# A change to a kernel

A Trainium2 kernel in Tile for eight cores. Each change is traced through the code before it is run; then its result is given, and at the end why.

## The inputs

From the reference program:

~~~python
kernel_name = 'mk_prb_d1_jaxref_r8_edb984'
~~~

The reference program's inputs, by name, type and shape, before any split over the cores:

~~~text
L0_attn_x: bfloat16 [16, 256, 128]
L0_attn_w_qkv: bfloat16 [128, 384]
L0_attn_w_out: bfloat16 [128, 128]
L0_attn_b_out: bfloat16 [128]
L0_attn_proj: bfloat16 [16, 8, 32]
L0_ffn_router_w: bfloat16 [8, 128]
L0_ffn_router_b: bfloat16 [8]
L0_ffn_temperature: bfloat16 [1]
L0_ffn_wg: bfloat16 [8, 128, 256]
L0_ffn_wp: bfloat16 [8, 128, 256]
L0_ffn_wo: bfloat16 [8, 256, 128]
~~~

## The kernel

This version passes the check below.

~~~python
import ml_dtypes
import numpy as np
from concourse import mybir
from concourse.libnrt import PhysicalAddress, get_dma_mask_from_physical, logical_to_physical_core_id
BF = mybir.dt.bfloat16
F32 = mybir.dt.float32
U32 = mybir.dt.uint32
ALU = mybir.AluOpType
AF = mybir.ActivationFunctionType
AX = mybir.AxisListType
def input_shard_spec():
    return {"L0_attn_x": (("core_a", "core_b", "hbm"), None, None)}
def _consts():
    p = np.arange(128)
    ident = np.eye(128)
    center = np.eye(128) - 1.0 / 128
    ne = np.zeros((128, 4, 32))
    for r in range(128):
        if r % 32 < 4:
            ne[r, r % 4, :] = -1.0
    nek = np.zeros((128, 16, 32))
    for r in range(64):
        nek[r, r % 16, :] = -1.0
    hh = np.arange(4)
    m16 = (p[:, None] // 8 == np.arange(16)[None, :]).astype(float)
    mproj = ((p[:, None] // 8) % 4 == hh[None, :]).astype(float)
    own = (p[:, None] // 32 == hh[None, :]).astype(float)
    mkv = np.concatenate([np.repeat(own, 8, axis=1), own], axis=1)
    a = np.concatenate([ident, center, m16, mproj], axis=1)
    c = np.concatenate([mkv, ne.reshape(128, 128), nek.reshape(128, 512)], axis=1)
    return a.astype(ml_dtypes.bfloat16), c.astype(ml_dtypes.bfloat16)
def kernel(tc, ins, outs):
    nc = tc.nc
    out = outs[0]
    x = ins["L0_attn_x"]
    V, A, G, PE, SP = nc.vector, nc.scalar, nc.gpsimd, nc.tensor, nc.sync
    def mm(o, l, r, start):
        PE.matmul(o, lhsT=l, rhs=r, start=start, stop=True, skip_group_check=True)
    ca, cc_ = _consts()
    blob_a = nc.inline_tensor(ca, name="cbloba")
    blob_c = nc.inline_tensor(cc_, name="cblobc")
    identf = nc.inline_tensor(np.eye(128, dtype=np.float32), name="identf")
    with (
        tc.sbuf_pool(name="sb", bufs=1) as sb,
        tc.sbuf_pool(name="wk", bufs=4) as wk,
        tc.psum_pool(name="ps", bufs=7) as ps,
        tc.psum_pool(name="pt", bufs=1) as pt,
    ):
        recv = [sb.tile([128, 8, 256], BF, name=f"recv{b}") for b in range(2)]
        A.preload_act_table_set("natural_log_exp_and_others")
        with tc.collective(replica_groups=[list(range(8))], shared_outs=[r[:] for r in recv], sems=2) as cc:
            xt = sb.tile([128, 4, 128], BF, name="xt")
            SP.dma_start(out=xt[:].rearrange("p (b n) d -> p b (n d)", b=2),
                         in_=x.rearrange("b (p n) d -> p b (n d)", n=2))
            ca_t = sb.tile([128, 276], BF, name="ca")
            A.dma_start(out=ca_t[:], in_=blob_a[:])
            wqkv = sb.tile([128, 384], BF, name="wqkv")
            A.dma_start(out=wqkv[:], in_=ins["L0_attn_w_qkv"][:, :])
            wr8 = sb.tile([8, 128], BF, name="wr8")
            SP.dma_start(out=wr8[:], in_=ins["L0_ffn_router_w"][:, :])
            pd = sb.tile([128, 32], BF, name="pd")
            SP.dma_start(out=pd[:], in_=ins["L0_attn_proj"].rearrange("h j f -> (h j) f"))
            rb = sb.tile([128, 8], BF, name="rb")
            SP.dma_start(out=rb[:], in_=ins["L0_ffn_router_b"][:].unsqueeze(0).to_broadcast([128, 8]))
            tb = sb.tile([128, 1], BF, name="tb")
            SP.dma_start(out=tb[:], in_=ins["L0_ffn_temperature"][:].unsqueeze(0).to_broadcast([128, 1]))
            idf = sb.tile([128, 128], F32, name="idf")
            SP.dma_start(out=idf[:], in_=identf[:])
            wg = sb.tile([128, 8, 256], BF, name="wg")
            wp = sb.tile([128, 8, 256], BF, name="wp")
            wo = sb.tile([128, 8, 2, 128], BF, name="wo")
            SP.dma_start(out=wg[:, 0:4, :], in_=ins["L0_ffn_wg"][0:4].rearrange("e d f -> d e f"))
            cc_t = sb.tile([128, 676], BF, name="cct")
            SP.dma_start(out=cc_t[:], in_=blob_c[:])
            SP.dma_start(out=wg[:, 4:8, :], in_=ins["L0_ffn_wg"][4:8].rearrange("e d f -> d e f"))
            wout = sb.tile([128, 128], BF, name="wout")
            SP.dma_start(out=wout[:], in_=ins["L0_attn_w_out"][:, :])
            bo = sb.tile([1, 4, 128], BF, name="bo")
            SP.dma_start(out=bo[:], in_=ins["L0_attn_b_out"][:].unsqueeze(0).unsqueeze(0).to_broadcast([1, 4, 128]))
            for k in range(2):
                e4 = slice(4 * k, 4 * k + 4)
                SP.dma_start(out=wp[:, e4, :], in_=ins["L0_ffn_wp"][e4].rearrange("e d f -> d e f"))
                SP.dma_start(out=wo[:, e4], in_=ins["L0_ffn_wo"][e4].rearrange("e (p t) d -> p e (t d)", t=2)
                             .rearrange("p e (t d) -> p e t d", t=2))
            idb = ca_t[:, 0:128]
            cen = ca_t[:, 128:256]
            m16 = ca_t[:, 256:272]
            mproj = ca_t[:, 272:276]
            mkv = cc_t[:, 0:36]
            ne = cc_t[:, 36:164]
            nek = cc_t[:, 164:676]
            vo = sb.tile([128, 4, 4, 36], BF, name="vo")
            mqp = sb.tile([128, 4, 4, 32], BF, name="mqp")
            ones_b = sb.tile([128, 128], BF, name="ones_b")
            ones_f = sb.tile([128, 128], F32, name="ones_f")
            eps = sb.tile([128, 1], F32, name="eps")
            bfull = sb.tile([128, 16, 32], BF, name="bfull")
            pb = sb.tile([128, 4, 32], BF, name="pb")
            st = sb.tile([128, 4, 6], F32, name="st")
            mv = sb.tile([128, 4, 2], F32, name="mv")
            rstd = sb.tile([128, 4, 1], F32, name="rstd")
            wkh = sb.tile([128, 128], BF, name="wkh")
            wkl = sb.tile([128, 128], BF, name="wkl")
            xT = sb.tile([128, 512], BF, name="xT")
            xn = sb.tile([128, 4, 128], BF, name="xn")
            xnT = sb.tile([128, 512], BF, name="xnT")
            res = sb.tile([128, 4, 128], F32, name="res")
            rwT = sb.tile([128, 8], BF, name="rwT")
            rwh = sb.tile([128, 8], BF, name="rwh")
            rwl = sb.tile([128, 8], BF, name="rwl")
            it = sb.tile([128, 1], F32, name="it")
            Wh = sb.tile([128, 512], BF, name="Wh")
            Wl = sb.tile([128, 512], BF, name="Wl")
            qhi = sb.tile([128, 512], BF, name="qhi")
            mk = sb.tile([128, 4, 16], F32, name="mk")
            mkp = sb.tile([128, 4, 2, 16], BF, name="mkp")
            kvm = sb.tile([128, 8, 36], BF, name="kvm")
            mqT = sb.tile([128, 512], BF, name="mqT")
            gT = sb.tile([32, 128], BF, name="gT")
            kp = [sb.tile([128, 512], BF, name=f"kp{i}") for i in range(4)]
            qp = [sb.tile([128, 512], BF, name=f"qp{c}") for c in range(4)]
            rg = [sb.tile([128, 2, 256], BF, name=f"rg{u}") for u in range(16)]
            hh = [sb.tile([128, 2, 256], BF, name=f"h{u}") for u in range(16)]
            xg = [sb.tile([128, 2, 256], BF, name=f"xg{u}") for u in range(8)]
            fin = [sb.tile([128, 256], BF, name=f"fin{b}") for b in range(2)]
            def tile32(name):
                return sb.tile([128, 2, 2, 8], F32, name=name)
            def bank(name, dt=F32, n=512):
                return ps.tile([128, n], dt, name=name, tag="b")
            def zbank(name):
                return bank(name)
            def tiny(shape, name, dt=F32):
                return pt.tile(shape, dt, name=name, tag="t")
            def blk(i):
                return slice(128 * i, 128 * i + 128)
            def G_(u):
                b, e = divmod(u, 8)
                t = bank("gp")
                for f in range(2):
                    mm(t[:, 256 * f:256 * f + 256], wg[:, e, :].rearrange("p (m t) -> p t m", t=2)[:, f, :],
                       xnT[:, 256 * b:256 * b + 256], f == 0)
                A.activation(rg[u][:].rearrange("p f t -> p (f t)"), t[:], AF.Relu)
            POOL_X = (2, 4, 6)
            POOL_H = (3, 6, 9, 12)
            def XG(v, pool=None):
                pool = v in POOL_X if pool is None else pool
                b, e2 = divmod(v, 4)
                t = zbank("gb")
                for k in range(2):
                    for n in range(2):
                        j = n * 16 + b * 8 + 2 * e2 + k
                        mm(t[:, 256 * k + 128 * n:256 * k + 128 * n + 128],
                           idb[0:32, j:j + 1].to_broadcast([32, 128]), gT[:], k == 0 and n == 0)
                xx = xnT[:, 256 * b:256 * b + 256].unsqueeze(1).to_broadcast([128, 2, 256])
                if pool:
                    gs = wk.tile([128, 512], BF, name="gs")
                    A.copy(out=gs[:], in_=t[:])
                    G.tensor_tensor(out=xg[v][:], in0=gs[:].rearrange("p (k t) -> p k t", k=2), in1=xx, op=ALU.mult)
                else:
                    V.tensor_tensor(out=xg[v][:], in0=t[:].rearrange("p (k t) -> p k t", k=2), in1=xx, op=ALU.mult)
            def H(u):
                pool = u in POOL_H
                b, e = divmod(u, 8)
                t = zbank("pp")
                for f in range(2):
                    mm(t[:, 256 * f:256 * f + 256], wp[:, e, :].rearrange("p (m t) -> p t m", t=2)[:, f, :],
                       xg[u // 2][:, u % 2, :], f == 0)
                ho = hh[u][:].rearrange("p f t -> p (f t)")
                ro = rg[u][:].rearrange("p f t -> p (f t)")
                if pool:
                    pc = wk.tile([128, 512], BF, name="pc")
                    A.copy(out=pc[:], in_=t[:])
                    G.tensor_tensor(out=ho, in0=pc[:], in1=ro, op=ALU.mult)
                else:
                    V.tensor_tensor(out=ho, in0=t[:], in1=ro, op=ALU.mult)
            accs = []
            def O(u):
                b, e = divmod(u, 8)
                for f in range(2):
                    for n in range(2):
                        mm(accs[0][:, 128 * (2 * b + n):128 * (2 * b + n) + 128], hh[u][:, f, 128 * n:128 * n + 128], wo[:, e, f, :], False)
            def bc8(a):
                return a.unsqueeze(3).to_broadcast([128, 2, 2, 8])
            def bcn(a):
                return a.rearrange("p (b e) -> p b e", b=2).unsqueeze(1).to_broadcast([128, 2, 2, 8])
            def part1():
                V.memset(mqp[:], 0.0)
                V.memset(vo[:], 1.0)
                G.memset(eps[:], 1e-5)
                G.memset(ones_f[:], 1.0)
                G.memset(ones_b[:], 1.0)
                wb = [bank("warm")]
                zr = mqp[:].rearrange("p b c k -> p (b c k)")
                def warm(n, cols=512):
                    for _ in range(n):
                        mm(wb[0][:, 0:cols], zr[:, 0:128], zr[:, 0:cols], True)
                warm(5)
                xTp = bank("xTp", BF)
                for i in range(4):
                    PE.transpose(xTp[:, blk(i)], xt[:, i, :], idb)
                for i in range(4):
                    V.bn_stats(out=st[:, i, :], in_=xt[:, i, :])
                for i in range(4):
                    V.bn_aggr(out=mv[:, i, :], in_=st[:, i, :])
                A.copy(out=xT[:], in_=xTp[:])
                rwp = tiny([128, 8], "rwp")
                mm(rwp[:], wr8[:], idb[0:8, 0:8], True)
                V.tensor_copy(out=rwT[:], in_=rwp[:])
                warm(1, 256)
                wkt = bank("wkt", F32, 128)
                mm(wkt[:], wqkv[:, 128:256], cen, True)
                A.activation(rstd[:], mv[:, :, 1:2], AF.Ln, bias=eps[:])
                A.activation(rstd[:], rstd[:], AF.Exp, scale=-0.5)
                A.copy(out=wkh[:], in_=wkt[:])
                rwc = tiny([128, 8], "rwc")
                mm(rwc[:], cen, rwT[:], True)
                warm(1)
                V.tensor_copy(out=rwh[:], in_=rwc[:])
                V.tensor_tensor(out=rwl[:], in0=rwc[:], in1=rwh[:], op=ALU.subtract)
                V.tensor_tensor(out=wkl[:], in0=wkt[:], in1=wkh[:], op=ALU.subtract)
                G.tensor_tensor(out=bfull[:], in0=pd[:].unsqueeze(1).to_broadcast([128, 16, 32]),
                                in1=m16.unsqueeze(2).to_broadcast([128, 16, 32]), op=ALU.mult)
                G.tensor_tensor(out=pb[:], in0=pd[:].unsqueeze(1).to_broadcast([128, 4, 32]),
                                in1=mproj.unsqueeze(2).to_broadcast([128, 4, 32]), op=ALU.mult)
                sp = tiny([128, 2, 2, 8], "sp")
                for n in range(2):
                    for b in range(2):
                        mm(sp[:, n, b, :], xT[:, blk(2 * b + n)], rwh[:], n == 0 and b == 0)
                        mm(sp[:, n, b, :], xT[:, blk(2 * b + n)], rwl[:], False)
                for i in range(4):
                    V.tensor_scalar(out=xn[:, i, :], in0=xt[:, i, :], scalar1=mv[:, i, 0:1], scalar2=rstd[:, i, :],
                                    op0=ALU.subtract, op1=ALU.mult)
                Wp = bank("Wp")
                bf = bfull[:].rearrange("p h f -> p (h f)")
                mm(Wp[:], wkh[:], bf, True)
                mm(Wp[:], wkl[:], bf, False)
                warm(1)
                xnp = bank("xnp", BF)
                for i in range(4):
                    PE.transpose(xnp[:, blk(i)], xn[:, i, :], idb)
                A.copy(out=Wh[:], in_=Wp[:])
                A.copy(out=xnT[:], in_=xnp[:])
                S = tile32("S")
                rview = rstd[:].rearrange("p (b n) o -> p n (b o)", b=2)
                V.tensor_tensor(out=S[:], in0=sp[:], in1=bc8(rview), op=ALU.mult)
                V.tensor_scalar(out=it[:], in0=tb[:], scalar1=0.1, scalar2=None, op0=ALU.max)
                V.tensor_tensor(out=S[:], in0=S[:], in1=rb[:].unsqueeze(1).unsqueeze(1).to_broadcast([128, 2, 2, 8]),
                                op=ALU.add)
                V.reciprocal(it[:], it[:])
                mx = sb.tile([128, 2, 2], F32, name="mx")
                V.tensor_reduce(out=mx[:], in_=S[:], op=ALU.max, axis=AX.X)
                D = tile32("D")
                V.tensor_tensor(out=D[:], in0=S[:], in1=bc8(mx[:]), op=ALU.subtract)
                V.tensor_tensor(out=Wl[:], in0=Wp[:], in1=Wh[:], op=ALU.subtract)
                warm(1)
                cmT = tiny([16, 2, 128], "cmT")
                for n in range(2):
                    PE.transpose(cmT[:, n, :], D[:, n].rearrange("p b e -> p (b e)"), idf[:])
                E = tile32("E")
                A.activation(E[:], D[:], AF.Exp, scale=it[:])
                cmx = sb.tile([16, 1], BF, name="cmx")
                V.tensor_reduce(out=cmx[:], in_=cmT[:].rearrange("p n t -> p (n t)"), op=ALU.max, axis=AX.X)
                G.tensor_tensor(out=res[:], in0=xt[:], in1=xn[:], op=ALU.add)
                zk = {}
                def ZK(i):
                    z = bank("zk")
                    zk[i] = z
                    mm(z[:], xT[:, blk(i)], Wh[:], True)
                    mm(z[:], xT[:, blk(i)], Wl[:], False)
                def MK(i):
                    V.tensor_reduce(out=mk[:, i, :], in_=zk[i][:].rearrange("p (h f) -> p h f", h=16), op=ALU.max, axis=AX.X)
                rs = sb.tile([128, 2, 2], F32, name="rs")
                r = sb.tile([128, 2, 2], F32, name="r")
                rb16 = sb.tile([128, 2, 2], BF, name="rb16")
                Bb = sb.tile([128, 2, 2, 8], BF, name="Bb")
                wf = sb.tile([128, 2, 2, 8], F32, name="wf")
                ci = sb.tile([128, 16], F32, name="ci")
                B = tile32("B")
                def S_rows(src, last):
                    V.tensor_reduce(out=rs[:], in_=src[:], op=ALU.add, axis=AX.X)
                    with nc.allow_low_precision(reason="row factor of a sum over 256 rows"):
                        V.reciprocal(r[:] if last else rb16[:], rs[:])
                def S_w(t):
                    cs = tiny([128, 16], "cs")
                    if t == 2:
                        V.tensor_tensor(out=wf[:], in0=B[:], in1=bc8(r[:]), op=ALU.mult)
                        for n in range(2):
                            mm(cs[:], ones_f[:], wf[:, n].rearrange("p b e -> p (b e)"), n == 0)
                    else:
                        for n in range(2):
                            for b in range(2):
                                mm(cs[:, 8 * b:8 * b + 8], rb16[:, n, b:b + 1].to_broadcast([128, 128]), Bb[:, n, b, :],
                                   n == 0 and b == 0)
                    return cs
                def S_cols(cs):
                    V.reciprocal(ci[:], cs[:])
                    V.tensor_tensor(out=B[:], in0=B[:], in1=bcn(ci[:]), op=ALU.mult)
                def MKP(b):
                    i2 = slice(2 * b, 2 * b + 2)
                    V.tensor_copy(out=mkp[:, i2, 0, :], in_=mk[:, i2, :])
                    V.tensor_tensor(out=mkp[:, i2, 1, :], in0=mk[:, i2, :], in1=mkp[:, i2, 0, :], op=ALU.subtract)
                def MKT(b):
                    t = bank("mkTp", BF, 128)
                    PE.transpose(t[0:64, :], mkp[:, 2 * b:2 * b + 2].rearrange("p i k h -> p (i k h)"), idb)
                    s = sb.tile([64, 128], BF, name=f"mkT{b}")
                    A.copy(out=s[:], in_=t[0:64, :])
                    return s
                def KP(i, s):
                    r_ = slice(32 * (i % 2), 32 * (i % 2) + 32)
                    mm(zk[i][:], s[r_, :], nek[r_, :], False)
                    A.activation(kp[i][:], zk[i][:], AF.Exp, scale=rstd[:, i, :])
                pbf = pb[:].rearrange("p h f -> p (h f)")
                zq = {}
                def ZQ(cs_):
                    for c in cs_:
                        zq[c] = bank("zq")
                    for i in range(4):
                        for c in cs_:
                            q_ = slice(32 * c, 32 * c + 32)
                            mm(zq[c][:, blk(i)], qhi[q_, blk(i)], pbf[q_, :], i == 0)
                def MQ(c):
                    V.tensor_reduce(out=mqp[:, :, c, 0:4], in_=zq[c][:].rearrange("p (b h f) -> p b h f", b=4, h=4),
                                    op=ALU.max, axis=AX.X)
                qps = bank("qps")
                mm(qps[:], wqkv[:, 0:128], xnT[:], True)
                A.copy(out=qhi[:], in_=qps[:])
                M2 = tiny([128, 16], "M2")
                S_rows(E, False)
                ZK(0)
                mm(M2[:], cmx[:].to_broadcast([16, 128]), idb[0:16, 0:16], True)
                F = tile32("F")
                V.tensor_tensor(out=F[:], in0=D[:], in1=bcn(M2[:]), op=ALU.subtract)
                A.activation(Bb[:], F[:], AF.Exp, scale=it[:])
                A.activation(B[:], F[:], AF.Exp, scale=it[:])
                MK(0)
                ZK(1)
                cs = S_w(0)
                vps = bank("vps")
                for i in range(4):
                    mm(vps[:, blk(i)], xnT[:, blk(i)], wqkv[:, 256:384], i == 0)
                A.copy(out=vo[:, :, :, 0:32], in_=vps[:].rearrange("p (b c k) -> p b c k", b=4, c=4))
                S_cols(cs)
                G.tensor_copy(out=Bb[:], in_=B[:])
                S_rows(B, False)
                G_(0)
                ZK(2)
                G_(1)
                cs = S_w(1)
                MK(1)
                G_(2)
                S_cols(cs)
                MKP(0)
                S_rows(B, True)
                s0 = MKT(0)
                ZK(3)
                G_(3)
                cs = S_w(2)
                MK(2)
                KP(0, s0)
                KP(1, s0)
                MK(3)
                S_cols(cs)
                MKP(1)
                G_(4)
                s1 = MKT(1)
                G_(5)
                KP(2, s1)
                KP(3, s1)
                ZQ((0, 1))
                R = sb.tile([128, 2, 2], F32, name="R")
                m8 = tile32("m8")
                Z = tile32("Z")
                for n in range(2):
                    for b in range(2):
                        V.max(out=m8[:, n, b, :], in_=B[:, n, b, :])
                V.tensor_reduce(out=R[:], in_=B[:], op=ALU.add, axis=AX.X)
                s2 = sb.tile([128, 2, 2], F32, name="s2")
                V.tensor_tensor(out=s2[:], in0=m8[:, :, :, 0], in1=m8[:, :, :, 1], op=ALU.add)
                V.memset(m8[:, :, :, 2:8], -1.0)
                V.scalar_tensor_tensor(out=R[:], in0=rs[:], scalar=1e-8, in1=R[:], op0=ALU.mult, op1=ALU.add)
                for n in range(2):
                    for b in range(2):
                        V.match_replace(out=Z[:, n, b, :], in_to_replace=m8[:, n, b, :], in_values=B[:, n, b, :],
                                        imm_value=0.0)
                V.scalar_tensor_tensor(out=s2[:], in0=R[:], scalar=1e-8, in1=s2[:], op0=ALU.mult, op1=ALU.add)
                V.tensor_tensor(out=Z[:], in0=B[:], in1=Z[:], op=ALU.subtract)
                V.reciprocal(s2[:], s2[:])
                gg = sb.tile([128, 2, 2, 8], BF, name="gg")
                V.tensor_tensor(out=gg[:], in0=Z[:], in1=bc8(s2[:]), op=ALU.mult)
                MQ(0)
                gTp = tiny([32, 128], "gTp", BF)
                PE.transpose(gTp[:], gg[:].rearrange("p n b e -> p (n b e)"), idb)
                V.tensor_copy(out=gT[:], in_=gTp[:])
                G_(6)
                XG(0)
                MQ(1)
                ZQ((2, 3))
                XG(1)
                G_(7)
                kvp = bank("kvp", F32, 288)
                kv = kvp[:].rearrange("p (b c k) -> p b c k", b=2, c=4)
                for c in range(4):
                    for i in range(4):
                        mm(kv[:, i // 2, c, :], kp[i][:, blk(c)], vo[:, i, c, :], c == 0 and i == 0)
                MQ(2)
                H(0)
                MQ(3)
                V.tensor_tensor(out=kvm[:], in0=kvp[:].rearrange("p (g k) -> p g k", k=36),
                                in1=mkv.unsqueeze(1).to_broadcast([128, 8, 36]), op=ALU.mult)
                accs.append(bank("acc"))
                mm(accs[0][:], ones_b[0:1, :], bo[:].rearrange("p i d -> p (i d)"), True)
                H(1)
                mqTp = bank("mqTp", BF)
                for i in range(4):
                    PE.transpose(mqTp[:, blk(i)], mqp[:, i].rearrange("p c k -> p (c k)"), idb)
                A.copy(out=mqT[:], in_=mqTp[:])
                XG(2)
                def ZT(cs_):
                    z = {}
                    for c in cs_:
                        z[c] = bank("zT")
                        q_ = slice(32 * c, 32 * c + 32)
                        mm(z[c][:], pbf[q_, :], qhi[q_, :], True)
                    for c in cs_:
                        q_ = slice(32 * c, 32 * c + 32)
                        mm(z[c][:], ne[q_, :], mqT[q_, :], False)
                    for c in cs_:
                        A.activation(qp[c][:], z[c][:], AF.Exp)
                H(2)
                ZT((0, 1))
                O(0)
                XG(3)
                G_(8)
                H(3)
                ZT((2, 3))
                O(1)
                H(4)
                G_(9)
                XG(4)
                H(5)
                O(2)
                OUT1(0)
                G_(10)
                O(3)
                H(6)
                XG(5)
                O(4)
                H(7)
                OUT2(0)
                G_(11)
                O(5)
                OUT1(1)
                H(8)
                OUT3(0)
                O(6)
                O(7)
                FIN(0)
            def part2():
                G_(12)
                H(9)
                OUT2(1)
                XG(6)
                H(10)
                G_(13)
                O(8)
                OUT3(1)
                H(11)
                O(9)
                G_(14)
                XG(7)
                H(12)
                O(10)
                G_(15)
                H(13)
                O(11)
                H(14)
                O(12)
                H(15)
                O(13)
                O(14)
                O(15)
                FIN(1)
            ops = {}
            def OUT1(b):
                op = bank("op", F32, 288)
                ov = op[:].rearrange("p (n c k) -> p n c k", n=2, c=4)
                for n in range(2):
                    i = 2 * b + n
                    for c in range(4):
                        mm(ov[:, n, c, :], qp[c][:, blk(i)], kvm[:, 4 * b + c, :], n == 0 and c == 0)
                rd = wk.tile([128, 2, 4, 4], F32, name="rd")
                V.tensor_scalar(out=rd[:], in0=ov[:, :, :, 32:36], scalar1=1e-6, scalar2=None, op0=ALU.add)
                V.reciprocal(rd[:], rd[:])
                o = wk.tile([128, 2, 128], BF, name="o")
                for n in range(2):
                    V.tensor_tensor(out=o[:, n, :].rearrange("p (c h d) -> p c h d", c=4, h=4),
                                    in0=ov[:, n, :, 0:32].rearrange("p c (h d) -> p c h d", h=4),
                                    in1=rd[:, n].unsqueeze(3).to_broadcast([128, 4, 4, 8]), op=ALU.mult)
                ops[b] = o
            def OUT2(b):
                o = ops[b]
                oTp = bank("oTp", BF, 256)
                for n in range(2):
                    PE.transpose(oTp[:, blk(n)], o[:, n, :], idb)
                oT = wk.tile([128, 256], BF, name="oT")
                A.copy(out=oT[:], in_=oTp[:])
                ops[b] = oT
            def OUT3(b):
                for n in range(2):
                    mm(accs[0][:, 128 * (2 * b + n):128 * (2 * b + n) + 128], ops[b][:, blk(n)], wout[:], False)
            def FIN(b):
                V.tensor_tensor(out=fin[b][:], in0=accs[0][:, 256 * b:256 * b + 256],
                                in1=res[:, 2 * b:2 * b + 2, :].rearrange("p n d -> p (n d)"), op=ALU.add)
            ov = [out.rearrange("(r b) (p n) d -> b p r (n d)", b=2, n=2)[b] for b in range(2)]
            def send(b):
                for arm in tc.SwitchCoreId([mybir.EngineType.Pool], n=128):
                    r = arm.logical % 8
                    base = arm.logical - r
                    if r == 0:
                        if b == 0:
                            cc.wait_entry_barrier(synchronizes=[r_[:] for r_ in recv])
                        else:
                            inc = 0
                            for s in range(1, 8):
                                m = get_dma_mask_from_physical(
                                    logical_to_physical_core_id(base + s, arm.node_id_4), arm.pa.phys)
                                inc += bin(m).count("1")
                            for k in range(2):
                                cc.wait_inc(cc.sems[k], inc, acquire=[recv[k][:]])
                                G.dma_start(out=ov[k][:, 1:8], in_=recv[k][:, 1:8])
                    else:
                        dst = PhysicalAddress.from_phys(
                            logical_to_physical_core_id(base, arm.node_id_4), node_id=arm.node_id_4)
                        cc.remote_dma(
                            recv[b][:, r, :], fin[b][:], remote_sem=cc.sems[b], pid=dst.pnc, routing_id=dst.rid,
                            dma_engine_mask=get_dma_mask_from_physical(arm.pa.phys, dst.phys))
            with tc.manual_schedule():
                part1()
            SP.dma_start(out=ov[0][:, 0], in_=fin[0][:])
            send(0)
            with tc.manual_schedule():
                part2()
            SP.dma_start(out=ov[1][:, 0], in_=fin[1][:])
            send(1)
~~~

## The check

Each version is built for the chip and then run in the instruction-level simulator with its race detector on. The run must end, and the outputs must be finite and agree with the reference within bounds. A version can fail by a data race, a semaphore race, a deadlock, NaN or inf, wrong values, a read of memory that it has not written, or a refusal by the build. The simulator fills memory that was never written with NaN and refuses most reads of bytes that still belong to an earlier tile. Tile gives a tile its slot at its first write; tiles of one tag take their slots in the order in which the code first writes them, while other ready work may be reordered; a deadlock over slots is found when the kernel is built. The race detector takes semaphore waits and drains, with what follows from them, as order. Queue order serves between TensorE's matmuls and transposes, except in the row-tile case below; on another engine it does not order a compute instruction's write after an earlier compute instruction's read, whatever the distance. It also counts as data races, when nothing orders them, two engines on one PSUM bank and 32-partition quadrant, reads included; two matmuls from different row tiles of one tiling mode into one bank and quadrant; and two Pool instructions in which different Q7 cores both read or both write the same 16 partitions, the cores being counted from each operand's start partition. A wait on an engine's compute instruction covers its earlier compute instructions. Most reads of SBUF or PSUM bytes last written under another tensor's name are refused, padding included.

## Change 1, to the kernel above

~~~diff
--- before.py
+++ after.py
@@ -45,6 +45,7 @@
         tc.sbuf_pool(name="wk", bufs=4) as wk,
         tc.psum_pool(name="ps", bufs=7) as ps,
         tc.psum_pool(name="pt", bufs=1) as pt,
+        tc.psum_pool(name="pw", bufs=1) as pw,
     ):
         recv = [sb.tile([128, 8, 256], BF, name=f"recv{b}") for b in range(2)]
         A.preload_act_table_set("natural_log_exp_and_others")
@@ -140,8 +141,8 @@
                     mm(t[:, 256 * f:256 * f + 256], wg[:, e, :].rearrange("p (m t) -> p t m", t=2)[:, f, :],
                        xnT[:, 256 * b:256 * b + 256], f == 0)
                 A.activation(rg[u][:].rearrange("p f t -> p (f t)"), t[:], AF.Relu)
-            POOL_X = (2, 4, 6)
-            POOL_H = (3, 6, 9, 12)
+            POOL_X = (1, 3, 5, 7)
+            POOL_H = (1, 5, 9, 13)
             def XG(v, pool=None):
                 pool = v in POOL_X if pool is None else pool
                 b, e2 = divmod(v, 4)
@@ -189,12 +190,12 @@
                 G.memset(eps[:], 1e-5)
                 G.memset(ones_f[:], 1.0)
                 G.memset(ones_b[:], 1.0)
-                wb = [bank("warm")]
+                wb = pw.tile([128, 128], F32, name="warm")
                 zr = mqp[:].rearrange("p b c k -> p (b c k)")
-                def warm(n, cols=512):
+                def warm(n):
                     for _ in range(n):
-                        mm(wb[0][:, 0:cols], zr[:, 0:128], zr[:, 0:cols], True)
-                warm(5)
+                        mm(wb[:], zr[:, 0:128], zr[:, 0:128], True)
+                warm(20)
                 xTp = bank("xTp", BF)
                 for i in range(4):
                     PE.transpose(xTp[:, blk(i)], xt[:, i, :], idb)
@@ -206,7 +207,7 @@
                 rwp = tiny([128, 8], "rwp")
                 mm(rwp[:], wr8[:], idb[0:8, 0:8], True)
                 V.tensor_copy(out=rwT[:], in_=rwp[:])
-                warm(1, 256)
+                warm(2)
                 wkt = bank("wkt", F32, 128)
                 mm(wkt[:], wqkv[:, 128:256], cen, True)
                 A.activation(rstd[:], mv[:, :, 1:2], AF.Ln, bias=eps[:])
@@ -214,7 +215,7 @@
                 A.copy(out=wkh[:], in_=wkt[:])
                 rwc = tiny([128, 8], "rwc")
                 mm(rwc[:], cen, rwT[:], True)
-                warm(1)
+                warm(4)
                 V.tensor_copy(out=rwh[:], in_=rwc[:])
                 V.tensor_tensor(out=rwl[:], in0=rwc[:], in1=rwh[:], op=ALU.subtract)
                 V.tensor_tensor(out=wkl[:], in0=wkt[:], in1=wkh[:], op=ALU.subtract)
@@ -227,32 +228,36 @@
                     for b in range(2):
                         mm(sp[:, n, b, :], xT[:, blk(2 * b + n)], rwh[:], n == 0 and b == 0)
                         mm(sp[:, n, b, :], xT[:, blk(2 * b + n)], rwl[:], False)
-                for i in range(4):
+                def XN(i):
                     V.tensor_scalar(out=xn[:, i, :], in0=xt[:, i, :], scalar1=mv[:, i, 0:1], scalar2=rstd[:, i, :],
                                     op0=ALU.subtract, op1=ALU.mult)
+                S = tile32("S")
+                rview = rstd[:].rearrange("p (b n) o -> p n (b o)", b=2)
+                V.tensor_tensor(out=S[:], in0=sp[:], in1=bc8(rview), op=ALU.mult)
+                XN(0)
+                V.tensor_tensor(out=S[:], in0=S[:], in1=rb[:].unsqueeze(1).unsqueeze(1).to_broadcast([128, 2, 2, 8]),
+                                op=ALU.add)
+                XN(1)
+                mx = sb.tile([128, 2, 2], F32, name="mx")
+                V.tensor_reduce(out=mx[:], in_=S[:], op=ALU.max, axis=AX.X)
+                XN(2)
+                D = tile32("D")
+                V.tensor_tensor(out=D[:], in0=S[:], in1=bc8(mx[:]), op=ALU.subtract)
+                XN(3)
+                V.tensor_scalar(out=it[:], in0=tb[:], scalar1=0.1, scalar2=None, op0=ALU.max)
+                V.reciprocal(it[:], it[:])
                 Wp = bank("Wp")
                 bf = bfull[:].rearrange("p h f -> p (h f)")
                 mm(Wp[:], wkh[:], bf, True)
                 mm(Wp[:], wkl[:], bf, False)
-                warm(1)
+                warm(4)
                 xnp = bank("xnp", BF)
                 for i in range(4):
                     PE.transpose(xnp[:, blk(i)], xn[:, i, :], idb)
                 A.copy(out=Wh[:], in_=Wp[:])
                 A.copy(out=xnT[:], in_=xnp[:])
-                S = tile32("S")
-                rview = rstd[:].rearrange("p (b n) o -> p n (b o)", b=2)
-                V.tensor_tensor(out=S[:], in0=sp[:], in1=bc8(rview), op=ALU.mult)
-                V.tensor_scalar(out=it[:], in0=tb[:], scalar1=0.1, scalar2=None, op0=ALU.max)
-                V.tensor_tensor(out=S[:], in0=S[:], in1=rb[:].unsqueeze(1).unsqueeze(1).to_broadcast([128, 2, 2, 8]),
-                                op=ALU.add)
-                V.reciprocal(it[:], it[:])
-                mx = sb.tile([128, 2, 2], F32, name="mx")
-                V.tensor_reduce(out=mx[:], in_=S[:], op=ALU.max, axis=AX.X)
-                D = tile32("D")
-                V.tensor_tensor(out=D[:], in0=S[:], in1=bc8(mx[:]), op=ALU.subtract)
                 V.tensor_tensor(out=Wl[:], in0=Wp[:], in1=Wh[:], op=ALU.subtract)
-                warm(1)
+                warm(4)
                 cmT = tiny([16, 2, 128], "cmT")
                 for n in range(2):
                     PE.transpose(cmT[:, n, :], D[:, n].rearrange("p b e -> p (b e)"), idf[:])
@@ -358,15 +363,15 @@
                 MK(2)
                 KP(0, s0)
                 KP(1, s0)
+                warm(6)
                 MK(3)
                 S_cols(cs)
                 MKP(1)
                 G_(4)
                 s1 = MKT(1)
+                warm(4)
+                ZQ((0, 1))
                 G_(5)
-                KP(2, s1)
-                KP(3, s1)
-                ZQ((0, 1))
                 R = sb.tile([128, 2, 2], F32, name="R")
                 m8 = tile32("m8")
                 Z = tile32("Z")
@@ -388,33 +393,38 @@
                 gg = sb.tile([128, 2, 2, 8], BF, name="gg")
                 V.tensor_tensor(out=gg[:], in0=Z[:], in1=bc8(s2[:]), op=ALU.mult)
                 MQ(0)
+                warm(6)
                 gTp = tiny([32, 128], "gTp", BF)
                 PE.transpose(gTp[:], gg[:].rearrange("p n b e -> p (n b e)"), idb)
                 V.tensor_copy(out=gT[:], in_=gTp[:])
+                KP(2, s1)
+                KP(3, s1)
+                MQ(1)
+                warm(4)
+                XG(0)
+                XG(1)
+                ZQ((2, 3))
                 G_(6)
-                XG(0)
-                MQ(1)
-                ZQ((2, 3))
-                XG(1)
-                G_(7)
+                MQ(2)
+                MQ(3)
+                H(0)
                 kvp = bank("kvp", F32, 288)
                 kv = kvp[:].rearrange("p (b c k) -> p b c k", b=2, c=4)
                 for c in range(4):
                     for i in range(4):
                         mm(kv[:, i // 2, c, :], kp[i][:, blk(c)], vo[:, i, c, :], c == 0 and i == 0)
-                MQ(2)
-                H(0)
-                MQ(3)
+                G_(7)
+                H(1)
                 V.tensor_tensor(out=kvm[:], in0=kvp[:].rearrange("p (g k) -> p g k", k=36),
                                 in1=mkv.unsqueeze(1).to_broadcast([128, 8, 36]), op=ALU.mult)
-                accs.append(bank("acc"))
-                mm(accs[0][:], ones_b[0:1, :], bo[:].rearrange("p i d -> p (i d)"), True)
-                H(1)
+                XG(2)
                 mqTp = bank("mqTp", BF)
                 for i in range(4):
                     PE.transpose(mqTp[:, blk(i)], mqp[:, i].rearrange("p c k -> p (c k)"), idb)
                 A.copy(out=mqT[:], in_=mqTp[:])
-                XG(2)
+                accs.append(bank("acc"))
+                mm(accs[0][:], ones_b[0:1, :], bo[:].rearrange("p i d -> p (i d)"), True)
+                H(2)
                 def ZT(cs_):
                     z = {}
                     for c in cs_:
@@ -426,52 +436,51 @@
                         mm(z[c][:], ne[q_, :], mqT[q_, :], False)
                     for c in cs_:
                         A.activation(qp[c][:], z[c][:], AF.Exp)
-                H(2)
+                G_(8)
+                XG(3)
+                O(0)
+                H(3)
                 ZT((0, 1))
-                O(0)
-                XG(3)
-                G_(8)
-                H(3)
+                G_(9)
+                H(4)
+                O(1)
                 ZT((2, 3))
-                O(1)
-                H(4)
-                G_(9)
-                XG(4)
                 H(5)
                 O(2)
+                G_(10)
+                XG(4)
+                H(6)
                 OUT1(0)
-                G_(10)
                 O(3)
-                H(6)
                 XG(5)
+                H(7)
                 O(4)
-                H(7)
+                G_(11)
+                H(8)
                 OUT2(0)
-                G_(11)
+                OUT1(1)
                 O(5)
-                OUT1(1)
-                H(8)
+                H(9)
+                G_(12)
                 OUT3(0)
+                XG(6)
                 O(6)
                 O(7)
                 FIN(0)
             def part2():
-                G_(12)
-                H(9)
+                H(10)
                 OUT2(1)
-                XG(6)
-                H(10)
+                XG(7)
+                H(11)
                 G_(13)
                 O(8)
                 OUT3(1)
-                H(11)
+                H(12)
                 O(9)
                 G_(14)
-                XG(7)
-                H(12)
+                H(13)
                 O(10)
                 G_(15)
-                H(13)
                 O(11)
                 H(14)
                 O(12)
~~~

### Trace

1. The diff, in order.
 - A new pool, `tc.psum_pool(name="pw", bufs=1)`, stands beside `ps` (7 buffers) and `pt` (1 buffer).
 - `POOL_X` becomes (1, 3, 5, 7) and `POOL_H` becomes (1, 5, 9, 13). This touches `gs`, `pc`, `xg` and `hh`.
 - `wb` becomes `pw.tile([128, 128], F32, name="warm")`. It was a tile of tag "b". `warm` loses its `cols` argument, and its counts change to 20, 2 and 4.
 - The `xn` loop becomes `XN(i)`, interleaved with `S`, `mx` and `D`, and the `it` lines move after `XN(3)`.
 - `warm` calls are added around `KP`, `MKT`, `MQ(0)` and `MQ(1)`.
 - `KP(2, s1)` and `KP(3, s1)` move behind the `gT` copy. `ZQ`, `XG`, `G_`, `H`, `kvp` and `acc` are reordered.
 - The tail of `part1` and the head of `part2` are reordered over `G_`, `XG`, `H`, `O` and `OUT`.

2. PSUM space, added up in bytes per partition. `bank` makes `ps.tile([128, n], dt, name=name, tag="b")`, and its largest tile is 512 F32 = 2,048 bytes. With `bufs=7` that is 7 × 2,048 = 14,336 bytes.
 `tiny` makes tiles of tag "t" in `pt`, one slot. The largest is `cmT`, 2 × 128 × 4 = 1,024 bytes per partition. The warm tile is 128 × 4 = 512 bytes.
 Unpadded, the sum is 14,336 + 1,024 + 512 = 15,872 bytes, which is below 16,384. Does Tile pack by bytes? Its pool rule pads a PSUM slot to one bank, so `pt` takes 2,048 and `pw` takes 2,048. The sum is then 14,336 + 2,048 + 2,048 = 18,432 bytes, or 9 banks.

3. What is available? The Trainium skill's page "PSUM — Partial Sum Buffer" gives 8 banks of 2 KiB per partition, 16,384 bytes in all. Before the change 7 + 1 = 8 banks were used, exactly the whole memory. The warm tile sat inside the seven slots of tag "b" and gave its slot back after its last accessor. The diff keeps `bufs=7` and `bufs=1` as context lines, so nothing is given up for the new bank. All three pools are opened in one `with` and close together, so they cannot share addresses over time. The demand exceeds the memory by 2,048 bytes.

4. Could `pw` remain empty and cost nothing? `wb = pw.tile([128, 128], F32, name="warm")` is first written by `mm(wb[:], zr[:, 0:128], zr[:, 0:128], True)` in `warm(20)`, so the slot is needed. Nor could it sit in the other half of the bank of `pt`. Slots are bank sized, and under Tile two live tiles never share a bank. If they did share, `warm(4)` writing on PE while `V.tensor_copy(out=rwh[:], in_=rwc[:])` reads `rwc` could meet in one bank and quadrant, so that reading gives no clean run either.

5. The warm operands. `zr` views `mqp`, 4 × 4 × 32 = 512 columns, and columns 0 to 127 are `mqp[:, 0]`. `V.memset(mqp[:], 0.0)` writes them before the first warm. The later `warm(6)` after `MQ(0)` reads columns which `MQ(0)` wrote; both are accesses to one tile that Tile tracks, and the product is never read. No wrong number comes from it.

6. `S`, `XN` and `it`. `S` reads `sp` and `rstd`, both earlier. `XN(0)` to `XN(3)` write all four `xn` blocks before `PE.transpose(xnp[:, blk(i)], xn[:, i, :], idb)`. `D` is written before the `cmT` transposes, and `it` gets its max and then its reciprocal before `A.activation(E[:], D[:], AF.Exp, scale=it[:])`. `Wl` still follows the copy to `Wh`. Each value has its writer first.

7. Does holding `zk[2]` and `zk[3]` longer starve tag "b"? They are held from `ZK` to the late `KP`. Between lie the `gp` of `G_(4)`, `mkTp`, `zq[0]`, `zq[1]` and the `gp` of `G_(5)`. That makes at most 2 + 5 = 7. The `gp` and `mkTp` tiles are read by ScalarE copies or activations that need nothing later. After `KP(3, s1)` both `zk` slots become free once their `Exp` is done. `MQ(0)` and `MQ(1)` free the `zq` slots before `ZQ((2, 3))`. No cycle shows here.

8. Users of `kp`, in the moved order. `kvp` reads `kp[0]` to `kp[3]`, and `KP(2, s1)` and `KP(3, s1)` precede it. `kvm` follows `kvp`. `mqTp` needs all four `MQ` calls; `MQ(3)` is before it. `ZT` needs `mqT`, and the copy precedes.

9. The expert pipeline, first, middle and last trips. `H(0)` needs `rg[0]` and `xg[0]`: `G_(0)` and `XG(0)` precede it. `H(1)` uses `xg[0]`. `H(2)` and `H(3)` use `xg[1]` from `XG(1)`, now through Pool from `gs`, with SBUF operands only, as the rule that GpSimd cannot touch PSUM demands.
 `H(8)` needs `rg[8]` and `xg[4]`: `G_(8)` and `XG(4)` precede it. `H(9)` needs `G_(9)`. `H(10)` uses `xg[5]` and `rg[10]`, present. `H(12)` uses `rg[12]` from `G_(12)` and `xg[6]` from `XG(6)`, both in `part1`. `H(15)` uses `xg[7]` and `rg[15]`.
 Each `O(u)` follows its `H(u)`. `accs.append(bank("acc"))` precedes `O(0)`, and its bias matmul starts the bank.

10. The sends. `FIN(0)` still follows `O(7)` and `OUT3(0)`, and `FIN(1)` closes `part2`; `send` and its semaphore counts are untouched.

11. Weighing. Every reordered value has a prior writer, and the riskiest of those moves, the late `KP`, closes in steps 7 and 8. The ninth bank is independent of schedule: 18,432 bytes are asked of 16,384 while the kernel is being built. The expected first failure is that the build finds no PSUM space for `pw`, before anything is simulated. A smaller chance remains that slots are packed in some other way.

Verdict before the run: the build refuses it (chance of passing: 4 in 100).

### Result

The version was refused by the build.

~~~text
ValueError: Not enough space for pool "pw" with 2 kb per partition, max_allocated=0 in MemoryType.PSUM. There was 0 banks left
Pool allocated at kernel.py:59
~~~

## Trying a fix

Steps 2 and 3 found it: pool "pw" asks "2 kb per partition", and "0 banks left" because `ps` holds 7 and `pt` 1 of 8. The repair must free one bank; `ps` can give it, so the dedicated warm bank stays.

~~~diff
--- before.py
+++ after.py
@@ -44,5 +44,5 @@
         tc.sbuf_pool(name="sb", bufs=1) as sb,
         tc.sbuf_pool(name="wk", bufs=4) as wk,
-        tc.psum_pool(name="ps", bufs=7) as ps,
+        tc.psum_pool(name="ps", bufs=6) as ps,
         tc.psum_pool(name="pt", bufs=1) as pt,
         tc.psum_pool(name="pw", bufs=1) as pw,
~~~

The pools now need 6 + 1 + 1 = 8 banks, exactly the 16,384 bytes. The risk is a slot deadlock in tag "b". In code order at most five tiles are live: four `zk` with the `gp` of `G_(3)`, or `zk[2]`, `zk[3]`, `zq[0]`, `zq[1]` with the `gp` of `G_(5)`. Later `acc` adds one to at most two others. Six slots suffice; a second fault in the reordering remains possible but unlikely. Chance of passing: 90 in 100.

The patched version passed the check.

The run confirms that eight banks build and that six slots of tag "b" bring no slot deadlock; the rest of the change passed with them, though no hunk was tested alone, and the patched version was not run on a chip. The patch cures the fault for the check and keeps the dedicated warm bank. It gives up one slot of tag "b", and with it some room for overlap. Sending the warm products back to tag "b" would also free the bank.

## Why change 1 failed

The pool rule decides the case: a PSUM slot is padded to one bank, so the 512 bytes of the warm tile are charged as a whole bank. The Trainium skill's page "PSUM — Partial Sum Buffer" sets the limit of eight banks. In the earlier passing kernel `wb = [bank("warm")]` drew on the slots of tag "b", so it cost no extra bank.

On a chip. The build refuses this version, so no program exists and nothing reaches a chip.

The trace in hindsight. Steps 2 and 3 decided it, and their arithmetic holds, the unpadded 15,872 included. Step 7 is incomplete: its list starts at `G_(4)`. After `ZK(2)` the code also writes the `gp` tiles of `G_(1)`, `G_(2)` and `G_(3)` and the `mkTp` of `MKT(0)`, while `zk[0]` and `zk[1]` are held until `KP(0, s0)` and `KP(1, s0)`. Its 2 + 5 = 7 also adds up tiles that are not all held at once: the `gp` of `G_(4)` and `mkTp` have had their last reader before the `gp` of `G_(5)` is written. The fullest point in code order is five, and six slots were enough. The refusal does not turn on this. The message settles the doubt left in step 11, that slots might be "packed in some other way". Step 4's remark on two tiles in one bank is a hypothetical that no run tests. The first run ended in the refusal, so nothing of the reordered code of steps 5 to 10 was simulated. The patched version keeps that order and passed, so it bears out what those steps conclude when taken together, that the moves bring no second fault, but it does not test any move alone.

To carry over. When a change adds a PSUM pool, count the banks of all pools open together, each slot rounded up to a whole bank, against eight; a slot that holds only a tile of 512 bytes still takes 2 KiB.
